# A change to a kernel

A Trainium2 kernel in raw Bass. Each change is traced through the code before it is run; then its result is given, and at the end why.

## The inputs

From the reference program:

~~~python
kernel_name = 'mk_perceiver_d1_seqx_r4_063c63'
~~~

The reference program's inputs, by name, type and shape:

~~~text
x: float32 [4, 256, 256]
ctx_1024: float32 [4, 4096, 256]
mask_BxS2_bf0: bool [4, 4096]
L0_xattn_Wq: float32 [256, 256]
L0_xattn_bq: float32 [256]
L0_xattn_Wkv: float32 [256, 512]
L0_xattn_bkv: float32 [512]
L0_xattn_Wout: float32 [256, 256]
L0_xattn_bout: float32 [256]
L0_attn_Wq: float32 [256, 256]
L0_attn_Wk: float32 [256, 256]
L0_attn_Wv: float32 [256, 256]
L0_attn_Wo: float32 [256, 256]
L0_attn_W_gamma: float32 [16]
L0_attn_b_gamma: float32 [16]
L0_attn_W_lambda: float32 [16]
L0_attn_b_lambda: float32 [16]
L0_ffn_gate_w: float32 [8, 256]
L0_ffn_wg: float32 [8, 128, 256]
L0_ffn_wu: float32 [8, 128, 256]
L0_ffn_wd: float32 [8, 256, 128]
L0_ffn_sg: float32 [128, 256]
L0_ffn_su: float32 [128, 256]
L0_ffn_sd: float32 [256, 128]
~~~

## The kernel

This version passes the check below. Parts that the changes do not touch are left out, as marked.

~~~python
from contextlib import ExitStack
import concourse.bass as bass
import concourse.mybir as mybir
from concourse.bass import ds
F32 = mybir.dt.float32
F32R = mybir.dt.float32r
BF16 = mybir.dt.bfloat16
U8 = mybir.dt.uint8
ALU = mybir.AluOpType
ACT = mybir.ActivationFunctionType
AX = mybir.AxisListType
P = 128
B, T, D = 4, 256, 256
S = 4096
H, HD = 16, 16
NC = D // P
NQ = T // P
NT = B * NQ
CH = 512
NCH = S // CH
KT = S // P
ROWS = 6 * HD
UNITS = 8
TASKS = 16
HPB = 4
LEAD = 22
SCALE = HD ** -0.5
LN_EPS = 1e-5
NORM_EPS2 = 1e-24
E, F = 8, 128
WEIGHTS_LOADED = 12 * 16
KEY_STATS = 10
K_PARTS = (0, 0, 0, 1, 1, 2)
Q_PARTS = (2, 1, 0, 1, 0, 0)
CTXT = 4
LAG = 3
HALF = S // 2
LAST = S - CH
FIRST = list(range(8)) + [16, 17] + list(range(8, 16)) + list(range(18, 22))
EARLY_TASKS = {5: [(), (), (0, 1), (1, 2), (2, 3)], 6: [(3, 4), (4, 5), (5, 6), (6, 7)],
               7: [(7, 8), (), (8, 9), (), (9, 10)], 9: [(), (10, 13), (13, 16)], 10: [(), (16, 18)]}
SECOND, THIRD, SPARE = 10, 16, 18
ROW_LOADS = (1 + 6) * 16
FIRST_LOADS = ROW_LOADS + 6 * 16
LOADS = 12 * 16
SPLIT_PASSES = [(w, t, c) for c in range(NC) for w, t in ((0, 0), (0, 1), (1, 0))]
def build(nc, x, ctx_, mask, Wq, bq, Wkv, bkv, Wout, bout, Aq, Ak, Av, Ao, W_g, b_g, W_l, b_l,
          gate_w, wg, wu, wd, sg, su, sd, out):
    with ExitStack() as top:
        sems = {}
        def sem(name):
            if name not in sems:
                sems[name] = top.enter_context(nc.semaphore(name))
            return sems[name]
        def sb(name, shape, dt=F32, scope=top):
            return scope.enter_context(nc.sbuf_tensor(name, shape, dt))
        ps = top.enter_context(nc.psum_tensor("ps", [P, 8, 512], F32))
        rho_dram = nc.dram_tensor("rho_scratch", [B, H, T], F32)
# ... lines 59 to 73 left out
        wkv = [sb(f"wkv_{n}", [P, NC, 2 * D], F32R, scope=loop) for n in ("high", "low")]
# ... lines 75 to 116 left out
        xn2 = sb("xn2", [P, NT, D], scope=rec)
        xn2T = sb("xn2T", [P, NC, B * T], scope=rec)
        k_sb = sb("k_sb", [P, NT, D], scope=rec)
        kk = sb("kk", [P, NT, D], scope=rec)
        kkb = [sb(f"kkb{i}", [P, NQ, D], scope=rec) for i in range(2)]
        ksq = xn2
        sm = {n: sb("sm_" + n, [P, NT * H], scope=rec)
              for n in ("ss", "ks", "rn", "t", "kbar", "ug", "ul", "eg", "el", "den", "rho", "kscale")}
        rhoT = sb("rhoT", [NT * H, P], scope=rec)
        starts = sb("starts", [P, HPB, T + P], scope=rec)
        rows = [sb(f"rows{i}", [P, H, T + P], scope=rec) for i in range(2)]
        dec = [sb(f"dec{i}", [P, HPB, T + P], scope=rec) for i in range(4)]
        qd = [sb(f"qd{i}", [P, HPB, T], scope=rec) for i in range(4)]
        vT = [sb(f"vT{i}", [P, T], scope=rec) for i in range(2)]
        yT = sb("yT", [P, H // HPB, B * T], scope=rec)
        rec.close()
        moe = ExitStack()
        wraw = [sb(f"wraw{i}", [P, 3, D], scope=moe) for i in range(2)]
        wT = [sb(f"wT{i}", [P, 3, D], scope=moe) for i in range(2)]
        g_raw = sb("g_raw", [E, D], scope=moe)
        gT = sb("gT", [P, NC, E], scope=moe)
        xn3 = sb("xn3", [P, NT, D], scope=moe)
        xn3T = sb("xn3T", [P, NC, B * T], scope=moe)
        lower = sb("lower", [P, E, E], scope=moe)
        lg = sb("lg", [P, NT, E], scope=moe)
        pr = sb("pr", [P, NT, E], scope=moe)
        mx8 = sb("mx8", [P, NT], scope=moe)
        sum8 = sb("sum8", [P, NT], scope=moe)
        ahead = sb("ahead", [P, NT, E, E], scope=moe)
        tie = sb("tie", [P, NT, E, E], scope=moe)
        rank = sb("rank", [P, NT, E], scope=moe)
        cw = sb("cw", [P, E, NT], scope=moe)
        cwe = [sb(f"cwe{i}", [P, NT], scope=moe) for i in range(2)]
        silu = [sb(f"silu{i}", [P, 512], scope=moe) for i in range(2)]
        hT = [sb(f"hT{i}", [P, B * T], scope=moe) for i in range(2)]
        moe.close()
        K_LOADED = 3 * LOADS + LOADS // 2
        def first_bank(n):
            return (4 if n >= SPARE else 6) + n % 2
        def early_range(c, place):
            at = EARLY_TASKS.get(c, [])
            return range(*at[place]) if place < len(at) and at[place] else range(0)
        def context_parts(c):
            return ctxT[c % CTXT], ctxT_low[c % CTXT]
        def context_bank(c):
            return 4 if c == 0 else 0
        def value_bank(c, pair):
            return (0 if c == NCH - 1 else 4) + pair
        block = top.enter_context(nc.Block())
        AHEAD = 27
        NCK = 2 * NCH
        @block.sync
        def _(sp):
            sp.dma_start(x_sb[:, :, :], x.rearrange("b (q p) d -> p (b q) d", p=P)).then_inc(sem("x_loaded"), 16)
            loads = [
# ... lines 172 to 178 left out
                (mask_u8[:, :, :], mask.rearrange("b (c k) -> c b k", k=P)),
            ] + [(gl_bc[:, i, :], w.partition_broadcast(P)) for i, w in enumerate((W_g, b_g, W_l, b_l))]
            for dst, src in loads:
                sp.dma_start(dst, src, allow_slow_non_contiguous=dst.shape[-1] == 2).then_inc(sem("weights_loaded"), 16)
            assert len(loads) * 16 == WEIGHTS_LOADED
            ctx_v = ctx_.rearrange("b (c t p) d -> p (b c) t d", p=P, t=4)
            with sp.Fori(0, B) as b:
                def key_rows(h, lo, hi, done):
                    slot, g, p0 = h % 4, h // 8, HD * (h % 8)
                    for r, part in enumerate(K_PARTS):
                        sp.dma_start(kslot[slot][r * HD:(r + 1) * HD, lo:hi], kp[p0:p0 + HD, g, part, lo:hi]).then_inc(done, 16)
                def query_rows(h, done):
                    slot, g, p0 = h % 4, h // 8, HD * (h % 8)
                    for r, part in enumerate(Q_PARTS):
                        sp.dma_start(qslot[slot][r * HD:(r + 1) * HD, :], qp[p0:p0 + HD, g, part, ds(b * T, T)]).then_inc(done, 16)
                def load_values(h):
                    if h < 2:
                        sp.wait_ge(sem("v_evacuated"), b * NCK + NCK)
                    else:
                        sp.wait_ge(sem("pv_done"), b * (H * UNITS) + (h - 1) * UNITS + 2)
                    sp.dma_start(vslot[h % 2][:, :, :], vall[:, h, :, :]).then_inc(sem(f"v_loaded{h % 2}"), 16)
# ... lines 200 to 249 left out
            def load_expert(i, buf, g3, u3, d3):
                sp.wait_ge(sem("w_transposed"), i + 1)
                done = sem(f"w_loaded{buf}")
                sp.dma_start(wraw[buf][:, 0, :], g3).then_inc(done, 16)
                sp.dma_start(wraw[buf][:, 1, :], u3).then_inc(done, 16)
                sp.dma_start(wraw[buf][:, 2, :].rearrange("p (c f) -> p c f", c=NC),
                             d3.rearrange("(c p) f -> p c f", p=P)).then_inc(done, 16)
# ... lines 257 to 269 left out
        def _(pool):
# ... lines 271 to 280 left out
            def inverse_root(name):
                pool.wait_ge(sem(name + "_var"), 1)
                pool.tensor_tensor(rstd[:, :], veps[:, :], mhalf[:, :], ALU.pow).then_inc(sem(name + "_root"), 1)
# ... lines 284 to 296 left out
            with pool.Fori(0, B) as b:
                for c in range(NCH):
                    cols = slice(c * CH, (c + 1) * CH)
                    for g in range(2):
                        pool.wait_ge(sem("k_mid"), b * NCK + (2 * c + g + 1))
                        if c or g:
                            pool.wait_ge(sem("k_low"), b * NCK + (2 * c + g))
                        pool.tensor_tensor(kp[:, g, 2, cols], r1[g][:, :], kp[:, g, 1, cols], ALU.subtract).then_inc(sem("k_low"), 1)
                def split_max(Hn, par):
                    pool.wait_ge(sem("nm_ready"), Hn + 3)
                    pool.wait_ge(sem("mt_transposed"), Hn + 1)
                    pool.sem_inc(sem("pool_past"), 1)
                    part = sem("mt_parts")
                    pool.tensor_copy(mt[:, par, :, 1], nm[:, par, :]).then_inc(part, 1)
                    pool.wait_ge(part, Hn * 4 + 9)
                    pool.tensor_tensor(nmr[:, :], nm[:, par, :], mt[:, par, :, 1], ALU.subtract).then_inc(part, 1)
                    pool.wait_ge(part, Hn * 4 + 10)
                    pool.sem_inc(sem("pool_past"), 1)
                    pool.tensor_copy(mt[:, par, :, 2], nmr[:, :]).then_inc(part, 1)
                    pool.wait_ge(part, Hn * 4 + 11)
                    pool.tensor_tensor(mt[:, par, :, 3], nmr[:, :], mt[:, par, :, 2], ALU.subtract).then_inc(part, 1)
                with pool.Fori(0, H // 2) as g:
                    for k in range(2):
                        split_max(b * H + (g * 2 + k), k)
            pool.wait_ge(sem("loop_done"), 1)
            pool.memset(starts[:, :, :], 0.0).then_inc(sem("starts0"), 1)
            pool.wait_ge(sem("starts0"), 1)
            for part, w in ((starts[:, :, 0:T], T), (starts[:, :, T:T + P], P)):
                pool.affine_select(out=part, in_=part, compare_op=ALU.not_equal, fill=1.0, base=0,
                                   pattern=[[0, HPB], [-1, w]], channel_multiplier=1).then_inc(sem("starts_ready"), 1)
            inverse_root("ln2")
            inverse_root("ln3")
            pool.wait_ge(sem("x2_ready"), 4)
            pool.memset(lower[:, :, :], 1.0).then_inc(sem("lower0"), 1)
            pool.wait_ge(sem("lower0"), 1)
            pool.affine_select(out=lower[:, :, :], in_=lower[:, :, :], compare_op=ALU.is_gt, fill=0.0, base=0,
                               pattern=[[1, E], [-1, E]], channel_multiplier=0).then_inc(sem("lower_ready"), 1)
        @block.tensor
        def _(pe):
            def transpose(dst, src, idt, **k):
                return pe.matmul(dst, src, idt, start=True, stop=True, is_transpose=True, **k)
            def transpose_all(name, src):
                if name == "on":
                    pe.wait_ge(sem("on_ready"), B)
                for c in range(NC):
                    for half in range(2):
                        for i in range(4):
                            t = half * 4 + i
                            if name != "on":
                                pe.wait_ge(sem(name + "_normed"), t + 1)
                            m = transpose(ps[:, 2 * c + half, i * P:(i + 1) * P], src[:, t, c * P:(c + 1) * P], ident[:, :])
                        m.then_inc(sem(name + "_turned"), 1)
            pe.sem_inc(sem("ctx_transposed"), 2)
            pe.sem_inc(sem("affinity"), 4)
            pe.sem_inc(sem("mixed"), 4)
            pe.sem_inc(sem("pv_done"), 2)
            pe.sem_inc(sem("accT_done"), 1)
            pe.sem_inc(sem("mt_transposed"), 2)
            pe.sem_inc(sem("w_transposed"), 2)
            pe.sem_inc(sem("down_done"), NT)
            pe.wait_ge(sem("ident_ready"), 2)
            transpose_all("ln1", sxn)
            pe.wait_ge(sem("ln1T_ready"), 4)
            pe.wait_ge(sem("weights_loaded"), WEIGHTS_LOADED)
            for g in range(2):
                for half in range(2):
                    i = 2 * g + half
                    for c in range(NC):
                        m = pe.matmul(ps[:, 4 + i, :], wq_sb[:, c, g * P:(g + 1) * P],
                                      sxnT[:, c, half * 512:(half + 1) * 512], start=c == 0, stop=c == NC - 1)
                    m.then_inc(sem("q_proj"), 1)
            pe.wait_ge(sem("wkv_low"), 1)
            def turn(b, c):
                pe.wait_ge(sem(f"ctx_loaded{c % 2}"), b * (8 * NCH) + 16 * (c // 2 + 1))
                if c:
                    pe.wait_ge(sem("ctxT_lows"), b * NCH + c)
                else:
                    pe.wait_ge(sem("max_read"), b * (H * TASKS) + 2)
                for dc in range(NC):
                    for t in range(4):
                        m = transpose(ps[:, context_bank(c) + dc, t * P:(t + 1) * P], ctx_raw[c % 2][:, t, dc * P:(dc + 1) * P], ident[:, :])
                m.then_inc(sem("ctx_transposed"), 1)
            def project_keys(b, c, early=None):
                pe.wait_ge(sem("ctxT_lows"), b * NCH + (c + 1))
                for g in range(2):
                    if c:
                        pe.wait_ge(sem("k_rest"), b * NCK + (2 * c - 1 + g))
                    for n, (wi, ti, dc) in enumerate(SPLIT_PASSES):
                        m = pe.matmul(ps[:, 2 + g, :], wkv[wi][:, dc, g * P:(g + 1) * P], context_parts(c)[ti][:, dc, :],
                                      start=n == 0, stop=n == len(SPLIT_PASSES) - 1)
                    m.then_inc(sem("k_proj"), 1)
                    if early:
                        early(c, 3 + g)
# ... lines 390 to 408 left out
                def max_product(H0, n, i, bank):
                    kc, qt = divmod(i % TASKS, NQ)
                    slot = (i // TASKS) % 4
                    pe.wait_ge(sem("max_read"), H0 * TASKS + (n + 1))
                    pe.matmul(ps[:, bank, :], qslot[slot][0:ROWS + 1, qt * P:(qt + 1) * P],
                              kslot[slot][0:ROWS + 1, kc * 512:(kc + 1) * 512], start=True, stop=True
                              ).then_inc(sem("s1_done"), 1)
# ... lines 416 to 428 left out
                def early_tasks(c, place):
                    for n in early_range(c, place):
                        first_tasks(n, n + 1)
# ... lines 432 to 439 left out
                def max_task(H0, i, g0):
                    hh, k = divmod(i, TASKS)
                    slot, turns = hh % 4, hh // 4
                    if k == 0 or i == LEAD:
                        if slot >= 2:
                            pe.wait_ge(sem(f"k_first{slot}"), b * ROW_LOADS + ROW_LOADS)
                        pe.wait_ge(sem(f"k_loaded{slot}"), b * K_LOADED + (g0 * LOADS + LOADS * turns + LOADS // 2))
                    max_product(H0, i, i, 4 + i % 2)
                def turn_max(H0, hh):
                    pe.wait_ge(sem("mt_parts"), H0 * 4 + (4 * hh + 12))
                    pe.wait_ge(sem("o_reduced"), H0 + (hh + 1))
                    bank = ps[96:100, 6 + hh % 2, 0:P].bitcast(BF16)
                    for qt in range(NQ):
                        m = transpose(bank[:, qt * P:(qt + 1) * P], mt[:, hh % 2, qt, :], identb[:, :], tile_position=(0, 96))
                    m.then_inc(sem("mt_transposed"), 1)
# ... lines 455 to 482 left out
                def weigh(H0, g0, s):
                    hh, u = divmod(s, UNITS)
                    pe.wait_ge(sem("exp_done"), H0 * UNITS + (s + 3))
                    if u == 0:
                        pe.wait_ge(sem("o_reduced"), H0 + (hh + 1))
                        pe.wait_ge(sem(f"v_loaded{hh % 2}"), b * (H * 8) + g0 * (HPB * 8) + 16 * (hh // 2 + 1))
                    for j in range(4):
                        m = pe.matmul(ps[32 * j:32 * j + HD + 1, 6 + hh % 2, 0:T], vslot[hh % 2][:, 4 * u + j, :],
                                      pT[s % 2][:, j, :], start=u == 0, stop=u == UNITS - 1, tile_position=(0, 32 * j))
                    m.then_inc(sem("pv_done"), 1)
# ... lines 493 to 513 left out
            def token_products(name, left, right, chunks):
                for t in range(NT):
                    for c in range(chunks):
                        m = pe.matmul(ps[:, 4 + t // 2, (t % 2) * D:(t % 2 + 1) * D], left[:, c, t * P:(t + 1) * P], right[:, c, :],
                                      start=c == 0, stop=c == chunks - 1)
                    if t % 2:
                        m.then_inc(sem(name), 1)
# ... lines 521 to 535 left out
            def project_queries(b, g):
                if not (g == 0 and isinstance(b, int) and b == 0):
                    pe.wait_ge(sem("rec_q_ready"), b * 2 + g)
                for i, w in enumerate((aqT, avT)):
                    for c in range(NC):
                        m = pe.matmul(ps[:, 0, i * T:(i + 1) * T], w[:, c, g * P:(g + 1) * P], xn2T[:, c, ds(b * T, T)],
                                      start=c == 0, stop=c == NC - 1)
                m.then_inc(sem("qv_proj"), 1)
# ... lines 544 to 558 left out
            def affinity_of(b, hg):
                o = 1 + 3 * (hg % 2)
                pe.wait_ge(sem("rec_q_ready"), b * 2 + (hg // 2 + 1))
                pe.wait_ge(sem("weighted"), b * 8 + (2 * hg + 6))
                for a in range(2):
                    pe.matmul(ps[:, o + a, :], vT[hg // 2][:, 0:P], qd[hg][:, 2 * a:2 * a + 2, :], start=True, stop=True)
                pe.matmul(ps[:, o + 2, :], vT[hg // 2][:, P:T], qd[hg][:, :, P:T], start=True, stop=True
                          ).then_inc(sem("affinity"), 1)
            def batch(b, kb, more=True):
                def mix(hg):
# ... lines 569 to 573 left out
                    for h in range(HPB):
                        col = slice((HPB * hg + h) * HD, (HPB * hg + h + 1) * HD)
                        pe.matmul(ps[32 * h:32 * h + HD, 7, 0:T], kkb[kb][:, 0, col], w[:, h, 0:T],
                                  start=True, stop=False, tile_position=(0, 32 * h))
# ... lines 578 to 588 left out
                mix(2)
                if more:
                    project_queries(b + 1, 1)
                    affinity_of(b + 1, 1)
                mix(3)
            affinity_of(0, 0)
            affinity_of(0, 1)
            with pe.Fori(0, B // 2 - 1) as b2:
                batch(b2 * 2, 0)
                batch(b2 * 2 + 1, 1)
            batch(B - 2, 0)
            batch(B - 1, 1, more=False)
            pe.wait_ge(sem("y_ready"), 4 * B + 1)
            pe.wait_ge(sem("weighted"), 8 * B + 8)
            token_products("y_proj", yT, aoT, H // HPB)
            def turn_weights(e, k, nth):
                pe.wait_ge(sem(f"w_loaded{k}"), nth)
                pe.wait_ge(sem("wT_ready"), e * 2 + 2)
                for i in range(2):
                    for c in range(NC):
                        transpose(ps[:, 0, (2 * i + c) * P:(2 * i + c + 1) * P], wraw[k][:, i, c * P:(c + 1) * P], ident[:, :])
                for c in range(NC):
                    m = transpose(ps[:, 1, c * P:(c + 1) * P], wraw[k][:, 2, c * P:(c + 1) * P], ident[:, :])
                m.then_inc(sem("w_transposed"), 1)
            def gate_up(e, k):
                pe.wait_ge(sem("wT_ready"), e * 2 + 3)
                for half in range(2):
                    pe.wait_ge(sem("h_ready"), e * 2 + (half + 1))
                    for i in range(2):
                        for c in range(NC):
                            m = pe.matmul(ps[:, 2 + 2 * half + i, :], wT[k][:, i, c * P:(c + 1) * P],
                                          xn3T[:, c, half * 512:(half + 1) * 512], start=c == 0, stop=c == NC - 1)
                    m.then_inc(sem("gu_done"), 1)
            def down(e, k):
                pe.wait_ge(sem("wT_ready"), e * 2 + 4)
                for t in range(NT):
                    pe.wait_ge(sem("h_ready"), e * 2 + (t // 4 + 3))
                    pe.wait_ge(sem("down_read"), e * NT + (t + 1))
                    pe.matmul(ps[:, 6 + t % 2, 0:D], hT[k][:, t * P:(t + 1) * P], wT[k][:, 2, :],
                              start=True, stop=True).then_inc(sem("down_done"), 1)
            def expert(e, k, turns, more=True):
                gate_up(e + 1, 1 - k)
                if more:
                    turn_weights(e + 2, k, turns * 48 + 96)
                down(e, k)
            turn_weights(0, 0, 48)
            pe.wait_ge(sem("gate_loaded"), 16)
            for c in range(NC):
                m = transpose(ps[:, 2, c * E:(c + 1) * E], g_raw[:, c * P:(c + 1) * P], ident[0:E, 0:E])
            m.then_inc(sem("gate_turned"), 1)
            pe.wait_ge(sem("gate_ready"), 1)
            pe.wait_ge(sem("wT_ready"), 4)
            transpose_all("ln3", xn3)
            pe.wait_ge(sem("ln3T_ready"), 4)
            gate_up(0, 0)
            for t in range(NT):
                for c in range(NC):
                    m = pe.matmul(ps[:, 6, t * E:(t + 1) * E], xn3T[:, c, t * P:(t + 1) * P], gT[:, c, :],
                                  start=c == 0, stop=c == NC - 1)
            m.then_inc(sem("logits"), 1)
            turn_weights(1, 1, 48)
            pe.wait_ge(sem("logits_read"), 1)
            with pe.Fori(0, E // 2 - 1) as e2:
                for k in range(2):
                    expert(e2 * 2 + k, k, e2)
            expert(E - 2, 0, E // 2 - 1)
            expert(E - 1, 1, E // 2 - 1, more=False)
            down(E, 0)
        @block.scalar
        def _(act):
            def copy(dst, src):
                return act.activation(dst, src, ACT.Copy)
            act.sem_inc(sem("exp_done"), 2)
            act.wait_ge(sem("weights_loaded"), WEIGHTS_LOADED)
            copy(wkv[0][:, :, :], wkv_sb[:, :, :]).then_inc(sem("wkv_high"), 1)
            act.sem_inc(sem("wT_ready"), 2)
            for i in range(4):
                act.wait_ge(sem("ln1_turned"), i + 1)
                copy(sxnT[:, i // 2, (i % 2) * 512:(i % 2 + 1) * 512], ps[:, i, :]).then_inc(sem("ln1T_ready"), 1)
            for i in range(4):
                g, half = divmod(i, 2)
                cols = slice(half * 512, (half + 1) * 512)
                act.wait_ge(sem("q_proj"), i + 1)
                act.activation(qp[:, g, 0, cols], ps[:, 4 + i, :], ACT.Identity, bias=bq_col[:, g:g + 1]).then_inc(sem("q_high"), 1)
                act.wait_ge(sem("q_rest"), i + 1)
                copy(qp[:, g, 1, cols], r1[i % 2][:, :]).then_inc(sem("q_mid"), 1)
            def evacuate(b, c):
                act.wait_ge(sem("ctx_transposed"), b * NCH + (c + 3))
                if c >= CTXT:
                    act.wait_ge(sem("v_proj"), b * NCK + 2 * (c - CTXT + 1))
                copy(ctxT[c % CTXT][:, :, :], ps[:, 0:2, :]).then_inc(sem("ctxT_ready"), 1)
            def key_parts(b, c):
                cols = slice(c * CH, (c + 1) * CH)
                for g in range(2):
                    act.wait_ge(sem("k_proj"), b * NCK + (2 * c + g + 1))
                    act.activation(kp[:, g, 0, cols], ps[:, 2 + g, :], ACT.Identity, bias=bk_col[:, g:g + 1]).then_inc(sem("k_high"), 1)
                for g in range(2):
                    act.wait_ge(sem("k_rest"), b * NCK + (2 * c + g + 1))
                    copy(kp[:, g, 1, cols], r1[g][:, :]).then_inc(sem("k_mid"), 1)
            evacuate(0, 1)
            key_parts(0, 0)
            def cross_attention(b, more=True):
                def values(c, pair):
                    act.wait_ge(sem("v_proj"), b * NCK + (2 * c + pair + 1))
                    kt = 4 * c + 2 * pair
                    copy(vall[:, :, kt:kt + 2, 0:HD].rearrange("p h k e -> p k h e"),
                         ps[:, value_bank(c, pair), :].rearrange("p (k h e) -> p k h e", k=2, h=H)).then_inc(sem("v_evacuated"), 1)
# ... lines 696 to 703 left out
                def qrow(H0, hh):
                    act.wait_ge(sem("mt_transposed"), H0 + (hh + 3))
                    copy(qslot[hh % 4][96:100, :], ps[96:100, 6 + hh % 2, 0:P].bitcast(BF16)).then_inc(sem("qrow_ready"), 1)
                def steps(H0, lo, hi, first=False, last=False):
                    for s in range(lo, hi):
# ... lines 709 to 715 left out
                        if u == 0 and not (first and hh == 0):
                            act.wait_ge(sem("pv_done"), H0 * UNITS + (s + 2))
                            act.wait_ge(sem("accT_done"), H0 + hh)
                            copy(accS[:, :], ps[:, 6 + (hh - 1) % 2, 0:T]).then_inc(sem("acc_copied"), 1)
                        if u == 6 and live and not (last and hh == HPB - 1):
                            qrow(H0, hh + 1)
# ... lines 722 to 732 left out
            cross_attention(B - 1, more=False)
            def turned(name, dst):
                for i in range(4):
                    act.wait_ge(sem(name + "_turned"), i + 1)
                    copy(dst[:, i // 2, (i % 2) * 512:(i % 2 + 1) * 512], ps[:, i, :]).then_inc(sem(name + "T_ready"), 1)
            turned("on", onT)
            for i, dst in enumerate((aqT, akT, avT)):
                act.wait_ge(sem("a_turned"), i + 1)
                copy(dst[:, :, :], ps[:, 4 + i, :].rearrange("p (c e) -> p c e", c=NC)).then_inc(sem("a_ready"), 1)
            turned("ln2", xn2T)
            for i in range(4):
                act.wait_ge(sem("rk_proj"), i + 1)
                pair = ps[:, 4 + i, :].rearrange("p (q e) -> p q e", q=2)
                copy(k_sb[:, 2 * i:2 * i + 2, :], pair).then_inc(sem("rk_ready"), 1)
                act.activation(ksq[:, 2 * i:2 * i + 2, :], pair, ACT.Square).then_inc(sem("rk_squared"), 1)
            def place(b, g):
                act.wait_ge(sem("qv_proj"), b * 2 + (g + 1))
                act.wait_ge(sem("affinity"), b * 4 + (2 * g + 2))
                for hg in (2 * g, 2 * g + 1):
                    for h in range(HPB):
                        r = HPB * (hg % 2) + h
                        act.activation(qd[hg][:, h, :], ps[:, 0, 0:T], ACT.Copy, scale=head_row[:, r:r + 1]).then_inc(sem("q_placed"), 1)
                copy(vT[g][:, :], ps[:, 0, T:2 * T]).then_inc(sem("rec_q_ready"), 1)
            def key_batch(b, kb):
                act.wait_ge(sem("mixed"), b * 4 + 1)
                copy(kkb[kb][:, :, :], kk[:, ds(b * NQ, NQ), :]).then_inc(sem("kkb_ready"), 1)
            def mixed(b, hg):
                act.wait_ge(sem("mixed"), b * 4 + (hg + 5))
                copy(yT[:, hg, ds(b * T, T)], ps[:, 7, 0:T]).then_inc(sem("y_ready"), 1)
            def batch(b, kb, more=True):
                mixed(b, 0)
                if more:
                    place(b + 1, 0)
                mixed(b, 1)
                mixed(b, 2)
                if more:
                    place(b + 1, 1)
                    key_batch(b + 1, 1 - kb)
                mixed(b, 3)
# ... lines 772 to 777 left out
            act.activation(sm["el"][:, :], sm["ul"][:, :], ACT.Exp).then_inc(sem("gate_exp"), 1)
            act.wait_ge(sem("rho_turned"), 1)
            copy(rhoT[:, :], ps[:, 3, 0:P]).then_inc(sem("rhoT_ready"), 1)
            place(0, 1)
            act.wait_ge(sem("ao_turned"), 1)
            copy(aoT[:, :, :], ps[:, 1:3, :].rearrange("p b (c e) -> p (b c) e", c=2)).then_inc(sem("aoT_ready"), 1)
            act.sem_inc(sem("y_ready"), 1)
            act.wait_ge(sem("kk_ready"), 1)
            key_batch(0, 0)
            with act.Fori(0, B // 2 - 1) as b2:
                batch(b2 * 2, 0)
                batch(b2 * 2 + 1, 1)
            batch(B - 2, 0)
            batch(B - 1, 1, more=False)
            def weights(e, k, reused=True):
                act.wait_ge(sem("w_transposed"), e + 3)
                if reused:
                    act.wait_ge(sem("gu_done"), e * 2 - 2)
                copy(wT[k][:, 0:2, :], ps[:, 0, :].rearrange("p (i f) -> p i f", i=2)).then_inc(sem("wT_ready"), 1)
                if reused:
                    act.wait_ge(sem("down_done"), e * NT)
                copy(wT[k][:, 2, :], ps[:, 1, 0:D]).then_inc(sem("wT_ready"), 1)
            def gates(e):
                for half in range(2):
                    act.wait_ge(sem("gu_done"), e * 2 + (half + 1))
                    act.wait_ge(sem("h_ready"), e * 2 + (half + 1))
                    act.activation(silu[half][:, :], ps[:, 2 + 2 * half, :], ACT.Silu).then_inc(sem("silu_done"), 1)
            weights(0, 0, reused=False)
            act.wait_ge(sem("gate_turned"), 1)
            copy(gT[:, :, :], ps[:, 2, 0:NC * E].rearrange("p (c e) -> p c e", c=NC)).then_inc(sem("gate_ready"), 1)
            turned("ln3", xn3T)
            gates(0)
            weights(1, 1, reused=False)
            act.wait_ge(sem("lg_shifted"), 1)
            act.activation(pr[:, :, :], lg[:, :, :], ACT.Exp).then_inc(sem("lg_exp"), 1)
            with act.Fori(0, E // 2 - 1) as e2:
                for k in range(2):
                    gates(e2 * 2 + (k + 1))
                    weights(e2 * 2 + (k + 2), k)
            gates(E - 1)
            weights(E, 0)
            gates(E)
        @block.vector
        def _(dve):
            def statistics(name, src, tiles):
                for t in tiles:
                    dve.bn_stats(stats[:, t, :], src[:, t, :]).then_inc(sem(name + "_stats"), 1)
            def normalise(name, n, src, dst, base):
                dve.wait_ge(sem(name + "_stats"), base * n + n)
                dve.sem_inc(sem("dve_past"), 1)
                for t in range(n):
                    dve.bn_aggr(mv[:, t, :], stats[:, t, :]).then_inc(sem(name + "_aggr"), 1)
                dve.wait_ge(sem(name + "_aggr"), base * n + n)
                dve.tensor_scalar(veps[:, 0:n], mv[:, 0:n, 1], LN_EPS, None, ALU.add).then_inc(sem(name + "_var"), 1)
                refine(name, rstd[:, 0:n], veps[:, 0:n], newt[:, 0:n], base)
                for t in range(n):
                    dve.tensor_scalar(dst[:, t, :], src[:, t, :], mv[:, t, 0:1], rstd[:, t:t + 1], ALU.subtract,
                                      ALU.mult).then_inc(sem(name + "_normed"), 1)
            def refine(name, y, v, tmp, base):
                step = sem(name + "_newton")
                dve.wait_ge(sem(name + "_root"), base + 1)
                dve.tensor_tensor(tmp, y, y, ALU.mult).then_inc(step, 1)
                dve.wait_ge(step, base * 4 + 1)
                dve.tensor_tensor(tmp, tmp, v, ALU.mult).then_inc(step, 1)
                dve.wait_ge(step, base * 4 + 2)
                dve.tensor_scalar(tmp, tmp, -0.5, 1.5, ALU.mult, ALU.add).then_inc(step, 1)
                dve.wait_ge(step, base * 4 + 3)
                dve.tensor_tensor(y, y, tmp, ALU.mult).then_inc(step, 1)
                dve.wait_ge(step, base * 4 + 4)
            dve.sem_inc(sem("max_read"), 2)
            dve.sem_inc(sem("nm_ready"), 2)
            dve.sem_inc(sem("o_reduced"), 2)
            dve.sem_inc(sem("h_ready"), 2)
# ... lines 851 to 856 left out
            dve.wait_ge(sem("wkv_high"), 1)
            dve.tensor_tensor(wkv[1][:, :, :], wkv_sb[:, :, :], wkv[0][:, :, :], ALU.subtract).then_inc(sem("wkv_low"), 1)
            dve.wait_ge(sem("ln1_normed"), NT)
            dve.tensor_tensor(x_sb[:, :, :], x_sb[:, :, :], bout_bc[:, :].unsqueeze(1).broadcast_to([P, NT, D]),
                              ALU.add).then_inc(sem("xb_ready"), 1)
            dve.tensor_scalar(mrow[:, :, :], mask_u8[:, :, :], -3e38, 10.0, ALU.mult, ALU.mult).then_inc(sem("mask_ready"), 1)
            for i in range(4):
# ... lines 864 to 866 left out
                dve.scalar_tensor_tensor(out=r1[i % 2][:, :], in0=ps[:, 4 + i, :], scalar=bq_col[:, g:g + 1],
                                         in1=qp[:, g, 0, cols], op0=ALU.add, op1=ALU.subtract).then_inc(sem("q_rest"), 1)
                dve.wait_ge(sem("q_mid"), i + 1)
                dve.wait_ge(sem("q_rest"), i + 1)
                dve.tensor_tensor(qp[:, g, 2, cols], r1[i % 2][:, :], qp[:, g, 1, cols], ALU.subtract).then_inc(sem("q_low"), 1)
            dve.wait_ge(sem("q_rest"), 4)
            dve.wait_ge(sem("q_low"), 4)
            dve.memset(ps[:, 6:8, :], 0.0).then_inc(sem("acc_zero"), 1)
            def context_low(b, c):
                high, low = context_parts(c)
                turned = ps[:, context_bank(c):context_bank(c) + 2, :]
                if c == 0:
                    dve.wait_ge(sem("ctx_transposed"), b * NCH + 3)
                    dve.tensor_copy(high[:, :, :], turned).then_inc(sem("ctxT_ready"), 1)
                dve.wait_ge(sem("ctxT_ready"), b * NCH + (c + 1))
                dve.tensor_tensor(low[:, :, :], turned, high[:, :, :], ALU.subtract).then_inc(sem("ctxT_lows"), 1)
            def key_rest(b, c, g):
                cols = slice(c * CH, (c + 1) * CH)
                dve.wait_ge(sem("k_high"), b * NCK + (2 * c + g + 1))
                if c:
                    dve.wait_ge(sem("k_low"), b * NCK + (2 * c - 1 + g))
                dve.scalar_tensor_tensor(out=r1[g][:, :], in0=ps[:, 2 + g, :], scalar=bk_col[:, g:g + 1],
                                         in1=kp[:, g, 0, cols], op0=ALU.add, op1=ALU.subtract).then_inc(sem("k_rest"), 1)
            def first_chunk(b):
                context_low(b, 1)
                key_rest(b, 0, 0)
                key_rest(b, 0, 1)
            context_low(0, 0)
            first_chunk(0)
            def cross_attention(b, more=True):
                def max_read(H0, n, i, bank):
                    hh, k = divmod(i, TASKS)
                    kc, qt = divmod(k, NQ)
                    par = hh % 2
                    if k == 0:
                        dve.wait_ge(sem("nm_ready"), H0 + (hh + 1))
                    dve.wait_ge(sem("s1_done"), H0 * TASKS + (n + 1))
                    dve.tensor_reduce(pm[:, par, qt, kc:kc + 1], ps[:, bank, :], AX.X, ALU.max).then_inc(sem("max_read"), 1)
                    if k == TASKS - 1:
                        dve.wait_ge(sem("max_read"), H0 * TASKS + (n + 3))
                        dve.wait_ge(sem("mt_parts"), H0 * 4 + (hh * 4 + 4))
                        dve.tensor_reduce(nm[:, par, :], pm[:, par, :, :], AX.X, ALU.max, negate=True).then_inc(sem("nm_ready"), 1)
                def first_tasks(lo, hi):
                    for n in range(lo, hi):
                        max_read(b * H, n, FIRST[n], first_bank(n))
                def early_tasks(c, place):
                    for n in early_range(c, place):
                        first_tasks(n, n + 1)
# ... lines 915 to 927 left out
                def steps(H0, g0, lo, hi, first=False, last=False):
                    for s in range(lo, hi):
                        hh, u = divmod(s, UNITS)
                        for i in (LEAD + 2 * s, LEAD + 2 * s + 1):
                            if not (last and i >= HPB * TASKS):
                                max_read(H0, i, i, 4 + i % 2)
                        if u == 3 and not (first and hh == 0):
                            dve.wait_ge(sem("accT_done"), H0 + (hh + 1))
                            dst = o_un[:, ds(g0 * (NQ * (HD + 1)) + (hh - 1) * NQ * (HD + 1), NQ * (HD + 1))]
                            dve.tensor_reduce(dst.rearrange("p (q c) -> p q c", q=NQ),
                                              ps[:, 6 + (hh - 1) % 2, T:2 * T].rearrange("p (q j c) -> p q c j", q=NQ, j=4)[:, :, 0:HD + 1, :],
                                              AX.X, ALU.add).then_inc(sem("o_reduced"), 1)
                Hb = b * H
                first_tasks(SPARE, LEAD)
# ... lines 942 to 956 left out
                mean = on[:, ds(b * NQ, NQ), :]
                dve.tensor_tensor(mean, mean, bv_bc[:, :].unsqueeze(1).broadcast_to([P, NQ, D]), ALU.add).then_inc(sem("on_ready"), 1)
            with dve.Fori(0, B - 1) as b:
                cross_attention(b)
# ... lines 961 to 970 left out
            for i in range(4):
                dve.wait_ge(sem("x_proj"), i + 1)
                dve.tensor_tensor(pairs(x_sb, i), bank2(4 + i), pairs(x_sb, i), ALU.add).then_inc(sem("x1_ready"), 1)
                dve.wait_ge(sem("x1_ready"), i + 1)
                statistics("ln2", x_sb, (2 * i, 2 * i + 1))
            normalise("ln2", NT, x_sb, xn2, 0)
            n = [0]
            def chain(name, ins):
                n[0] += 1
                ins.then_inc(sem(name), 1)
                dve.wait_ge(sem(name), n[0])
# ... lines 982 to 985 left out
            for i in range(4):
                cols = slice(2 * H * i, 2 * H * (i + 1))
                dve.wait_ge(sem("rk_ready"), i + 1)
                dve.tensor_reduce(sm["ks"][:, cols], heads(k_sb[:, 2 * i:2 * i + 2, :]), AX.X, ALU.add).then_inc(sem("k_sums"), 1)
                dve.wait_ge(sem("rk_squared"), i + 1)
                dve.tensor_reduce(sm["ss"][:, cols], heads(ksq[:, 2 * i:2 * i + 2, :]), AX.X, ALU.add).then_inc(sem("k_sums"), 1)
            dve.wait_ge(sem("k_sums"), 8)
            dve.tensor_scalar(sm["ss"][:, :], sm["ss"][:, :], NORM_EPS2, None, ALU.max).then_inc(sem("kn_var"), 1)
            dve.wait_ge(sem("kn_sqrt"), 1)
            dve.reciprocal(sm["rn"][:, :], sm["t"][:, :]).then_inc(sem("kn_root"), 1)
# ... lines 996 to 999 left out
            step(dve.tensor_tensor(hv(sm["ul"]), hv(sm["kbar"]), bc(2), ALU.mult))
            dve.tensor_tensor(hv(sm["ug"]), hv(sm["ug"]), bc(1), ALU.add).then_inc(sem("gates"), 1)
            dve.tensor_tensor(hv(sm["ul"]), hv(sm["ul"]), bc(3), ALU.add).then_inc(sem("gates"), 1)
            dve.wait_ge(sem("gate_exp"), 2)
            step(dve.tensor_scalar(sm["den"][:, :], sm["eg"][:, :], 1.0, None, ALU.add))
# ... lines 1005 to 1007 left out
            dve.wait_ge(sem("rho_ready"), 1)
            step(dve.tensor_scalar(sm["t"][:, :], sm["rho"][:, :], -1.0, 1.0, ALU.mult, ALU.add))
            step(dve.tensor_tensor(sm["kscale"][:, :], sm["t"][:, :], sm["rn"][:, :], ALU.mult))
            dve.tensor_tensor(heads(kk[:, :, :]), heads(k_sb[:, :, :]), sm["kscale"][:, :].unsqueeze(2).broadcast_to([P, NT * H, HD]),
# ... lines 1012 to 1014 left out
            def scan(b, kb, turns, hg):
                dve.wait_ge(sem(f"rows_loaded{hg}_{kb}"), turns * 32 + 32)
                dve.wait_ge(sem("mixed"), b * 4 + (hg + 1))
                row = rows[kb][:, 4 * hg:4 * hg + 4, :]
                dve.memset(row[:, :, 0:T + 1:T], 0.0).then_inc(sem("rows_cut"), 1)
                dve.wait_ge(sem("rows_cut"), b * 4 + (hg + 1))
                dve.tensor_tensor_scan(flat(dec[hg][:, :, :]), flat(row), flat(starts[:, :, :]), 0.0,
                                       ALU.mult, ALU.add).then_inc(sem("scan_done"), 1)
            def weight(b, hg):
                o = 1 + 3 * (hg % 2)
                dve.wait_ge(sem("affinity"), b * 4 + (hg + 5))
                dve.wait_ge(sem("scan_done"), b * 4 + (hg + 1))
                w1, w2 = dec[hg][:, :, 0:T], dec[hg][:, :, T:T + P]
                dve.tensor_tensor(w1, w1, ps[:, o:o + 2, :].rearrange("p a (h t) -> p (a h) t", h=2), ALU.mult).then_inc(sem("weighted"), 1)
                dve.tensor_tensor(w2, w2, ps[:, o + 2, :].rearrange("p (h t) -> p h t", h=4), ALU.mult).then_inc(sem("weighted"), 1)
            def batch(b, kb, turns, more=True):
                for hg in range(4):
                    weight(b, hg)
                    if hg < 3:
                        scan(b, kb, turns, hg + 1)
                    elif more:
                        scan(b + 1, 1 - kb, turns + kb, 0)
            dve.memset(ps[:, 7, :], 0.0).then_inc(sem("mix_zero"), 1)
            scan(0, 0, 0, 0)
            with dve.Fori(0, B // 2 - 1) as b2:
                batch(b2 * 2, 0, b2)
                batch(b2 * 2 + 1, 1, b2)
            batch(B - 2, 0, B // 2 - 1)
            batch(B - 1, 1, B // 2 - 1, more=False)
            for i in range(4):
                dve.wait_ge(sem("y_proj"), i + 1)
                dve.tensor_tensor(pairs(x_sb, i), bank2(4 + i), pairs(x_sb, i), ALU.add).then_inc(sem("x2_ready"), 1)
                dve.wait_ge(sem("x2_ready"), i + 1)
                statistics("ln3", x_sb, (2 * i, 2 * i + 1))
            normalise("ln3", NT, x_sb, xn3, 0)
            def values_of(e, k, first=False):
                for half in range(2):
                    dve.wait_ge(sem("silu_done"), e * 2 + (half + 1))
                    if not first:
                        dve.wait_ge(sem("down_done"), e * NT)
                    dve.tensor_tensor(hT[k][:, half * 512:(half + 1) * 512], silu[half][:, :], ps[:, 3 + 2 * half, :],
                                      ALU.mult).then_inc(sem("h_ready"), 1)
            values_of(0, 0, first=True)
            n[0] = 0
            dve.wait_ge(sem("logits"), 1)
            dve.tensor_copy(lg[:, :, :], ps[:, 6, 0:NT * E].rearrange("p (t e) -> p t e", e=E)).then_inc(sem("logits_read"), 1)
            dve.wait_ge(sem("logits_read"), 1)
            over_e = lambda t: t[:, :].unsqueeze(2).broadcast_to([P, NT, E])
            chain("route", dve.tensor_reduce(mx8[:, :], lg[:, :, :], AX.X, ALU.max))
            dve.tensor_tensor(lg[:, :, :], lg[:, :, :], over_e(mx8), ALU.subtract).then_inc(sem("lg_shifted"), 1)
            dve.wait_ge(sem("lg_exp"), 1)
            chain("route", dve.tensor_reduce(sum8[:, :], pr[:, :, :], AX.X, ALU.add))
            chain("route", dve.reciprocal(sum8[:, :], sum8[:, :]))
            chain("route", dve.tensor_tensor(pr[:, :, :], pr[:, :, :], over_e(sum8), ALU.mult))
# ... lines 1069 to 1076 left out
            chain("route", dve.tensor_tensor(flat2(tie), flat2(tie), lower[:, :, :].rearrange("p e f -> p (e f)").unsqueeze(1).broadcast_to([P, NT, E * E]), ALU.mult))
            chain("route", dve.tensor_tensor(flat2(ahead), flat2(ahead), flat2(tie), ALU.add))
            chain("route", dve.tensor_reduce(rank[:, :, :], ahead[:, :, :, :], AX.X, ALU.add))
            chain("route", dve.scalar_tensor_tensor(out=cw[:, :, :].rearrange("p e t -> p t e"), in0=rank[:, :, :], scalar=1.5,
                                           in1=pr[:, :, :], op0=ALU.is_lt, op1=ALU.mult))
            def add(e, k, shared=False):
                if not shared:
                    dve.wait_ge(sem("down_read"), e * NT + 2)
                    dve.tensor_copy(cwe[k][:, :], cw[:, ds(e, 1), :].rearrange("p o t -> p (o t)")).then_inc(sem("cwe_ready"), 1)
                for t in range(NT):
                    dve.wait_ge(sem("down_done"), e * NT + (NT + t + 1))
                    if not shared:
                        if t == 0:
                            dve.wait_ge(sem("cwe_ready"), e + 1)
                        dve.scalar_tensor_tensor(out=x_sb[:, t, :], in0=ps[:, 6 + t % 2, 0:D], scalar=cwe[k][:, t:t + 1],
                                                 in1=x_sb[:, t, :], op0=ALU.mult, op1=ALU.add).then_inc(sem("down_read"), 1)
                    else:
                        dve.tensor_tensor(x_sb[:, t, :], x_sb[:, t, :], ps[:, 6 + t % 2, 0:D], ALU.add).then_inc(sem("down_read"), 1)
            with dve.Fori(0, E // 2 - 1) as e2:
                for k in range(2):
                    values_of(e2 * 2 + (k + 1), 1 - k)
                    add(e2 * 2 + k, k)
            for e in (E - 2, E - 1):
                values_of(e + 1, 1 - e % 2)
                add(e, e % 2)
            add(E, 0, shared=True)
_INS = ['x', 'ctx_1024', 'mask_BxS2_bf0', 'L0_xattn_Wq', 'L0_xattn_bq', 'L0_xattn_Wkv', 'L0_xattn_bkv', 'L0_xattn_Wout',
        'L0_xattn_bout', 'L0_attn_Wq', 'L0_attn_Wk', 'L0_attn_Wv', 'L0_attn_Wo', 'L0_attn_W_gamma', 'L0_attn_b_gamma',
        'L0_attn_W_lambda', 'L0_attn_b_lambda', 'L0_ffn_gate_w', 'L0_ffn_wg', 'L0_ffn_wu', 'L0_ffn_wd', 'L0_ffn_sg',
        'L0_ffn_su', 'L0_ffn_sd']
def kernel(**inputs):
    import numpy as np
    import concourse.bacc as bacc
    from concourse.bass_utils import run_bass_kernel_spmd
    nc = bacc.Bacc("TRN2", target_bir_lowering=False, num_devices=1)
    arrays, args = {}, []
    for name in _INS:
        a = np.ascontiguousarray(inputs[name])
        arrays[f"in_{name}_dram"] = a
        args.append(nc.dram_tensor(f"in_{name}_dram", a.shape, mybir.dt.from_np(a.dtype), kind="ExternalInput").ap())
    o = nc.dram_tensor("out_0_dram", (B, T, D), F32, kind="ExternalOutput").ap()
    build(nc, *args, o)
    r = run_bass_kernel_spmd(nc, [arrays], core_ids=[0])
    return r.results[0]["out_0_dram"]
~~~

## The check

Each version is built for the chip and then run in the instruction-level simulator with its race detector on. The run must end, and the outputs must be finite and agree with the reference within bounds. A version can fail by a data race, a semaphore race, a deadlock, NaN or inf, wrong values, a read of memory that it has not written, or a refusal by the build. The simulator fills memory that was never written with NaN and refuses most reads of bytes that still belong to an earlier tile. The race detector takes semaphore waits and drains, with what follows from them, as order. Queue order serves between TensorE's matmuls and transposes, except in the row-tile case below; on another engine it does not order a compute instruction's write after an earlier compute instruction's read, whatever the distance. It also counts as data races, when nothing orders them, two engines on one PSUM bank and 32-partition quadrant, reads included; two matmuls from different row tiles of one tiling mode into one bank and quadrant; and two Pool instructions in which different Q7 cores both read or both write the same 16 partitions, the cores being counted from each operand's start partition. A wait on an engine's compute instruction covers its earlier compute instructions. Most reads of SBUF or PSUM bytes last written under another tensor's name are refused, padding included.

## Change 1, to the kernel above

~~~diff
--- before.py
+++ after.py
@@ -132,11 +132,13 @@
         rec.close()
         moe = ExitStack()
         wraw = [sb(f"wraw{i}", [P, 3, D], scope=moe) for i in range(2)]
-        wT = [sb(f"wT{i}", [P, 3, D], scope=moe) for i in range(2)]
+        wT = [[sb(f"wT{i}_{n}", [P, 2, D], F32R, scope=moe) for n in ("high", "low")] for i in range(2)]
+        wdT = [sb(f"wdT{i}", [P, D], scope=moe) for i in range(2)]
         g_raw = sb("g_raw", [E, D], scope=moe)
         gT = sb("gT", [P, NC, E], scope=moe)
         xn3 = sb("xn3", [P, NT, D], scope=moe)
         xn3T = sb("xn3T", [P, NC, B * T], scope=moe)
+        xn3T_parts = [sb(f"xn3T_{n}", [P, NC, B * T], F32R, scope=moe) for n in ("high", "low")]
         lower = sb("lower", [P, E, E], scope=moe)
         lg = sb("lg", [P, NT, E], scope=moe)
         pr = sb("pr", [P, NT, E], scope=moe)
@@ -331,6 +333,8 @@
             pool.wait_ge(sem("lower0"), 1)
             pool.affine_select(out=lower[:, :, :], in_=lower[:, :, :], compare_op=ALU.is_gt, fill=0.0, base=0,
                                pattern=[[1, E], [-1, E]], channel_multiplier=0).then_inc(sem("lower_ready"), 1)
+            pool.wait_ge(sem("ln3T_lows"), 4)
+            pool.tensor_tensor(xn3T[:, :, :], xn3T_parts[0][:, :, :], xn3T_parts[1][:, :, :], ALU.add).then_inc(sem("xn3T_whole"), 1)
         @block.tensor
         def _(pe):
             def transpose(dst, src, idt, **k):
@@ -354,6 +358,7 @@
             pe.sem_inc(sem("mt_transposed"), 2)
             pe.sem_inc(sem("w_transposed"), 2)
             pe.sem_inc(sem("down_done"), NT)
+            pe.sem_inc(sem("wT_lows"), 1)
             pe.wait_ge(sem("ident_ready"), 2)
             transpose_all("ln1", sxn)
             pe.wait_ge(sem("ln1T_ready"), 4)
@@ -604,6 +609,7 @@
             def turn_weights(e, k, nth):
                 pe.wait_ge(sem(f"w_loaded{k}"), nth)
                 pe.wait_ge(sem("wT_ready"), e * 2 + 2)
+                pe.wait_ge(sem("wT_lows"), e + 1)
                 for i in range(2):
                     for c in range(NC):
                         transpose(ps[:, 0, (2 * i + c) * P:(2 * i + c + 1) * P], wraw[k][:, i, c * P:(c + 1) * P], ident[:, :])
@@ -611,20 +617,21 @@
                     m = transpose(ps[:, 1, c * P:(c + 1) * P], wraw[k][:, 2, c * P:(c + 1) * P], ident[:, :])
                 m.then_inc(sem("w_transposed"), 1)
             def gate_up(e, k):
-                pe.wait_ge(sem("wT_ready"), e * 2 + 3)
+                pe.wait_ge(sem("wT_lows"), e + 2)
                 for half in range(2):
                     pe.wait_ge(sem("h_ready"), e * 2 + (half + 1))
                     for i in range(2):
-                        for c in range(NC):
-                            m = pe.matmul(ps[:, 2 + 2 * half + i, :], wT[k][:, i, c * P:(c + 1) * P],
-                                          xn3T[:, c, half * 512:(half + 1) * 512], start=c == 0, stop=c == NC - 1)
+                        for n, (wi, ti, c) in enumerate(SPLIT_PASSES):
+                            m = pe.matmul(ps[:, 2 + 2 * half + i, :], wT[k][wi][:, i, c * P:(c + 1) * P],
+                                          xn3T_parts[ti][:, c, half * 512:(half + 1) * 512],
+                                          start=n == 0, stop=n == len(SPLIT_PASSES) - 1)
                     m.then_inc(sem("gu_done"), 1)
             def down(e, k):
                 pe.wait_ge(sem("wT_ready"), e * 2 + 4)
                 for t in range(NT):
                     pe.wait_ge(sem("h_ready"), e * 2 + (t // 4 + 3))
                     pe.wait_ge(sem("down_read"), e * NT + (t + 1))
-                    pe.matmul(ps[:, 6 + t % 2, 0:D], hT[k][:, t * P:(t + 1) * P], wT[k][:, 2, :],
+                    pe.matmul(ps[:, 6 + t % 2, 0:D], hT[k][:, t * P:(t + 1) * P], wdT[k][:, :],
                               start=True, stop=True).then_inc(sem("down_done"), 1)
             def expert(e, k, turns, more=True):
                 gate_up(e + 1, 1 - k)
@@ -638,9 +645,11 @@
             m.then_inc(sem("gate_turned"), 1)
             pe.wait_ge(sem("gate_ready"), 1)
             pe.wait_ge(sem("wT_ready"), 4)
+            pe.wait_ge(sem("wT_lows"), 2)
             transpose_all("ln3", xn3)
-            pe.wait_ge(sem("ln3T_ready"), 4)
+            pe.wait_ge(sem("ln3T_lows"), 4)
             gate_up(0, 0)
+            pe.wait_ge(sem("xn3T_whole"), 1)
             for t in range(NT):
                 for c in range(NC):
                     m = pe.matmul(ps[:, 6, t * E:(t + 1) * E], xn3T[:, c, t * P:(t + 1) * P], gT[:, c, :],
@@ -793,10 +802,10 @@
                 act.wait_ge(sem("w_transposed"), e + 3)
                 if reused:
                     act.wait_ge(sem("gu_done"), e * 2 - 2)
-                copy(wT[k][:, 0:2, :], ps[:, 0, :].rearrange("p (i f) -> p i f", i=2)).then_inc(sem("wT_ready"), 1)
+                copy(wT[k][0][:, :, :], ps[:, 0, :].rearrange("p (i f) -> p i f", i=2)).then_inc(sem("wT_ready"), 1)
                 if reused:
                     act.wait_ge(sem("down_done"), e * NT)
-                copy(wT[k][:, 2, :], ps[:, 1, 0:D]).then_inc(sem("wT_ready"), 1)
+                copy(wdT[k][:, :], ps[:, 1, 0:D]).then_inc(sem("wT_ready"), 1)
             def gates(e):
                 for half in range(2):
                     act.wait_ge(sem("gu_done"), e * 2 + (half + 1))
@@ -805,7 +814,7 @@
             weights(0, 0, reused=False)
             act.wait_ge(sem("gate_turned"), 1)
             copy(gT[:, :, :], ps[:, 2, 0:NC * E].rearrange("p (c e) -> p c e", c=NC)).then_inc(sem("gate_ready"), 1)
-            turned("ln3", xn3T)
+            turned("ln3", xn3T_parts[0])
             gates(0)
             weights(1, 1, reused=False)
             act.wait_ge(sem("lg_shifted"), 1)
@@ -1046,7 +1055,16 @@
                 dve.tensor_tensor(pairs(x_sb, i), bank2(4 + i), pairs(x_sb, i), ALU.add).then_inc(sem("x2_ready"), 1)
                 dve.wait_ge(sem("x2_ready"), i + 1)
                 statistics("ln3", x_sb, (2 * i, 2 * i + 1))
+            def weights_low(e, k):
+                dve.wait_ge(sem("wT_ready"), e * 2 + 3)
+                dve.tensor_tensor(wT[k][1][:, :, :], ps[:, 0, :].rearrange("p (i f) -> p i f", i=2), wT[k][0][:, :, :],
+                                  ALU.subtract).then_inc(sem("wT_lows"), 1)
+            weights_low(0, 0)
             normalise("ln3", NT, x_sb, xn3, 0)
+            for i in range(4):
+                part = (slice(None), i // 2, slice((i % 2) * 512, (i % 2 + 1) * 512))
+                dve.wait_ge(sem("ln3T_ready"), i + 1)
+                dve.tensor_tensor(xn3T_parts[1][part], ps[:, i, :], xn3T_parts[0][part], ALU.subtract).then_inc(sem("ln3T_lows"), 1)
             def values_of(e, k, first=False):
                 for half in range(2):
                     dve.wait_ge(sem("silu_done"), e * 2 + (half + 1))
@@ -1092,12 +1110,16 @@
                                                  in1=x_sb[:, t, :], op0=ALU.mult, op1=ALU.add).then_inc(sem("down_read"), 1)
                     else:
                         dve.tensor_tensor(x_sb[:, t, :], x_sb[:, t, :], ps[:, 6 + t % 2, 0:D], ALU.add).then_inc(sem("down_read"), 1)
+            weights_low(1, 1)
             with dve.Fori(0, E // 2 - 1) as e2:
                 for k in range(2):
                     values_of(e2 * 2 + (k + 1), 1 - k)
+                    weights_low(e2 * 2 + (k + 2), k)
                     add(e2 * 2 + k, k)
             for e in (E - 2, E - 1):
                 values_of(e + 1, 1 - e % 2)
+                if e == E - 2:
+                    weights_low(E, 0)
                 add(e, e % 2)
             add(E, 0, shared=True)
 _INS = ['x', 'ctx_1024', 'mask_BxS2_bf0', 'L0_xattn_Wq', 'L0_xattn_bq', 'L0_xattn_Wkv', 'L0_xattn_bkv', 'L0_xattn_Wout',
~~~

### Trace

1. Hunks in order.
   - `wT` becomes two F32R pairs `[P, 2, D]`; `wdT` (F32) takes the down weights; `xn3T_parts` adds two F32R `[P, NC, 1024]` buffers.
   - Pool waits `ln3T_lows` 4, then writes `xn3T` as high + low and increments `xn3T_whole`.
   - PE adds 1 to `wT_lows` at the start. `turn_weights` waits `wT_lows` e+1 and `gate_up` waits e+2 with six passes; `down` reads `wdT`.
   - PE waits `wT_lows` 2 before the ln3 transposes, `ln3T_lows` 4 after them, and `xn3T_whole` before the logits.
   - ACT writes `wT[k][0]`, `wdT[k]`, `xn3T_parts[0]`.
   - DVE gains `weights_low` for experts 0, 1, 2..7 and 8, plus four ln3 low subtractions on banks 0 to 3.

2. Space. `wT` was 2·3·256·4 = 6144 bytes; now 4·2048 + 2·1024 = 10240. The parts add 2·8192 = 16384. The `moe` scope grows by 20 KiB to about 68 KiB. It opens after `rec.close()`, and printed `rec` buffers alone (rows 49152, dec 24576, qd 16384, yT 16384, five of about 8192 or less, and others) reach about 158 KiB. `rec` stays larger than `moe`.

3. Moved addresses over `rec` bytes. Could new writes land on live recurrence data? `wT[0][0]` and `wdT[0]` are written after `w_transposed` 3, which PE raises after `token_products("y_proj", ...)`, the last reader of `yT` and `aoT`. `wT[0][1]` follows `wT_ready` 3. The parts come after `ln3_turned`, and `lower` after `x2_ready` 4, itself after `y_proj` 4 and therefore after the final `y_ready` and `weighted` waits. `g_raw` moves from scope offset 12288 to 16384, and its DMA and the wait before it are in omitted lines, so nothing printed decides that one.

4. Operand legality. `gate_up` now multiplies F32R by F32R, weights `[P, 128]` and moving `[P, 512]`, into one 2 KiB bank. Every F32R operand is written under an F32R name by ACT copy or DVE subtract, as `wkv` is. Pool reads and writes SBUF only, which respects the Trainium skill's rule under PSUM that GpSimd has no PSUM access. The DVE subtracts have one PSUM input each, within the limit of one. `down` keeps F32 on both sides.

5. Arithmetic. `SPLIT_PASSES` gives (0,0), (0,1), (1,0) for each c: high·high + high·low + low·high. `start` falls on n=0 and `stop` on n=5, all in one bank with no other group opening there, so the `has_written` bits are cleared once. The dropped low·low term is tiny. For routing, `xn3T` is high plus low, close to the original value, and the gate product stays F32.

6. The preamble increment. Is `wT_lows` raised by PE and later DVE a semaphore race? PE executes `pe.sem_inc(sem("wT_lows"), 1)` before any wait of its own. The first DVE increment waits `wT_ready` 3, which needs ACT after `w_transposed` 3, which needs PE's `turn_weights(0, 0)`, behind that `sem_inc`. The two increments are ordered, and the wait for 1 can only be met by PE's own.

7. Start-up, values. `turn_weights(0,0)`: `wT_lows` 1, `wT_ready` 2, both from preambles. ACT copies bank 0 → `wT_ready` 3, bank 1 → 4. DVE waits 3 and reads bank 0 while ACT is on bank 1: different banks. DVE → `wT_lows` 2. PE waits `wT_ready` 4, `wT_lows` 2 and `gate_ready` before transposing into banks 0 to 3, so no reader remains on 0, 1 or 2. Does DVE stall before `normalise("ln3")` cause a cycle? Its wait needs PE after `y_proj`, which DVE never holds up there, and a weight load gated on `w_transposed` 1, already given.

8. ln3. PE raises `ln3_turned` per bank; ACT copies bank i; DVE waits `ln3T_ready` i+1 and subtracts bank i, while ACT has moved to i+1. After four, `ln3T_lows` is 4. PE's `gate_up(0,0)` overwrites banks 2 and 3 only after that wait, and `turn_weights(1,1)` overwrites 0 and 1 later still. Pool had already finished `inverse_root("ln3")` before its new wait, so its placement does not block `normalise`. The logits read `xn3T` after `xn3T_whole` 1.

9. Expert 1. `turn_weights(1,1)` waits `wT_ready` 4, `wT_lows` 2. ACT makes `wT_ready` 5 and 6, then computes `lg_exp`, which routing on DVE needs. DVE reaches `weights_low(1, 1)` after routing; its wait is 1·2+3 = 5, met. `wT_lows` becomes 3. No circular wait arises, since PE sits at `gate_up(1)` needing 3.

10. First loop trip. PE: `gate_up(1,1)` at `wT_lows` 3, then `turn_weights(2,0)` at `wT_lows` 3 and `wT_ready` 6, then `down(0,0)`. ACT: `gates(1)`, then `weights(2,0)` after `w_transposed` 5 and `gu_done` 2 → `wT_ready` 7. DVE: `values_of(1,1)`, `weights_low(2,0)` waiting 7, then `add(0,0)`. Could this lock? ACT's second copy waits `down_done` 16, which needs `add`; but 7 comes from the first copy, so DVE passes and adds. That closes it.

11. Reuse of `wT[0]`. ACT overwrites the high part for expert 2: PE's reads ended by `gu_done` 2, and DVE's read for expert 0 ended at `wT_lows` 2, which PE waited for before `w_transposed` 5. DVE overwrites the low part after `wT_ready` 7, inheriting the `gu_done` wait. Bank 0 is rewritten by `turn_weights(3,1)` only after `wT_lows` 4, which is DVE's read for expert 2. `wdT[0]` is rewritten after `down_done` 16, all eight products of `down(0)`.

12. Middle and last trips. Expert step 3: `gate_up(4)` wants 6 = 1 + experts 0..4, `turn_weights(5)` also 6. After the loop DVE has done 0..7, giving 9. Step 6: `gate_up(7)` wants 9, `turn_weights(8)` 9. DVE at e=6 does `values_of(7,1)`, then `weights_low(8,0)` waiting `wT_ready` 19 = 2+16+1. `wT_lows` is 10, and `gate_up(8)` wants 10. `add(6,0)` follows, freeing `down(6)` and ACT's second copy. All counts meet.

13. Weighing. The riskiest new access is the DVE read of bank 0 and write of `wT[k][1]`; `pe.wait_ge(sem("wT_lows"), e + 1)` and ACT's `gu_done` wait close both sides. The only remaining doubt is the relocated `g_raw` load, whose guard is not printed. The forecast is a pass.

Verdict before the run: it passes the check (chance of passing: 85 in 100).

### Result

The version passed the check.

## Why change 1 passed

A near version failed with a data race:

~~~text
PsumBankConflict: PSUM bank conflict (core 0): Activation READ(ps) and the earlier DVE READ(ps) both use PSUM bank 0, partitions 0-31, and nothing orders them: the earlier instruction is DVE instruction #1466 and engine Activation is only synchronized with DVE instructions through #1465.
Prior Instruction I-8686 : DVE TensorTensor wait:S[ln3T_ready]>=1 out=[dt.float32r@xn3T_low_set:[[2048, 128], [1, 512]]] in=[dt.float32@ps_set:[[4096, 128], [1, 512]], dt.float32r@xn3T_high_set:[[2048, 128], [1, 512]]] op=AluOpType.subtract  update:S[ln3T_lows]++1
[cut]
~~~

From that version to this one:

~~~diff
--- before.py
+++ after.py
@@ -334,4 +334,6 @@
             pool.affine_select(out=lower[:, :, :], in_=lower[:, :, :], compare_op=ALU.is_gt, fill=0.0, base=0,
                                pattern=[[1, E], [-1, E]], channel_multiplier=0).then_inc(sem("lower_ready"), 1)
+            pool.wait_ge(sem("ln3T_lows"), 4)
+            pool.tensor_tensor(xn3T[:, :, :], xn3T_parts[0][:, :, :], xn3T_parts[1][:, :, :], ALU.add).then_inc(sem("xn3T_whole"), 1)
         @block.tensor
         def _(pe):
@@ -646,7 +648,7 @@
             pe.wait_ge(sem("wT_lows"), 2)
             transpose_all("ln3", xn3)
-            pe.wait_ge(sem("ln3T_ready"), 8)
             pe.wait_ge(sem("ln3T_lows"), 4)
             gate_up(0, 0)
+            pe.wait_ge(sem("xn3T_whole"), 1)
             for t in range(NT):
                 for c in range(NC):
@@ -814,6 +816,4 @@
             copy(gT[:, :, :], ps[:, 2, 0:NC * E].rearrange("p (c e) -> p c e", c=NC)).then_inc(sem("gate_ready"), 1)
             turned("ln3", xn3T_parts[0])
-            for i in range(4):
-                copy(xn3T[:, i // 2, (i % 2) * 512:(i % 2 + 1) * 512], ps[:, i, :]).then_inc(sem("ln3T_ready"), 1)
             gates(0)
             weights(1, 1, reused=False)
~~~

The easiest place to break is the use of PSUM banks 0 to 3 after the ln3 transposes. ACT copies each bank once in `turned("ln3", xn3T_parts[0])`. DVE reads bank i only after `dve.wait_ge(sem("ln3T_ready"), i + 1)`, so on each bank the ACT read precedes the DVE read. PE reuses banks 2 and 3 only after `pe.wait_ge(sem("ln3T_lows"), 4)`, and banks 0 and 1 later still.

The full-precision `xn3T` that the logits need is built by Pool from the two SBUF parts, behind its own `ln3T_lows` 4 wait and guarded for PE by `xn3T_whole`. No further PSUM read is needed.

The near version instead had ACT run `copy(xn3T[...], ps[:, i, :])` over the same banks a second time. ACT waited for nothing from DVE there. The message names DVE I-8686, the subtraction waiting `ln3T_ready` >= 1, against an ACT read of bank 0. The ACT instruction is cut from the message; it is likely the first of the extra copies.

The deciding rule is that two engines on one bank and quadrant need an order, reads included. It comes from the check and the message. The Trainium skill's PSUM page agrees, reporting `PSUM_COLLISION` on trn2 for overlapping ScalarE and VectorE reads. The near version on a chip is not run.

The trace in hindsight. The forecast was right. Step 8 decided it: one ACT read per bank, then the DVE read, then PE's reuse behind `ln3T_lows` 4. It did not consider a second ACT read, the near version's fault. Step 2 is false in two totals. "about 68 KiB": the `moe` buffers sum to 68,032 bytes, about 66.4 KiB. "about 158 KiB": the printed `rec` buffers sum to 158,208 bytes, about 154.5 KiB. The conclusion that `rec` is larger stands. The other counts recompute, including `wT_lows` 9 after the loop and `wT_ready` 19 for expert 8. Step 3's doubt about the moved `g_raw`, which rested on left-out lines, is settled for the simulator only.

To carry over. When a second engine starts reading a PSUM bank to form a low part, list every read of that bank by the first engine and check that each is ordered against the new one, reads against reads included. An extra copy placed after the producer's signal is not covered by that signal.
